# A change to a kernel

A Trainium2 kernel in raw Bass. Each change is traced through the code before it is run; then its result is given, and at the end why.

## The inputs

From the reference program:

~~~python
kernel_name = 'mk_hybrid_d1_jaxref_r8_7ec2b7'
~~~

The reference program's inputs, by name, type and shape:

~~~text
L0_attn_a_x: float32 [16, 512, 128]
L0_attn_a_W_qkv: float32 [384, 128]
L0_attn_a_b_qkv: float32 [384]
L0_attn_a_W_out: float32 [128, 128]
L0_attn_a_b_out: float32 [128]
L0_attn_a_W_gate: float32 [128, 128]
L0_attn_a_b_gate: float32 [128]
L0_attn_a_scale_gain: float32 [11, 16]
L0_attn_a_W_qscale: float32 [11, 8]
L0_attn_a_identity_bypass: float32 [16]
L0_attn_b_A: float32 [128, 128]
L0_attn_b_B: float32 [128, 128]
L0_attn_b_C: float32 [128, 128]
L0_attn_b_gamma: float32 [128]
L0_attn_b_beta: float32 [128]
L0_ffn_Wg: float32 [8, 128]
L0_ffn_W1: float32 [8, 128, 512]
L0_ffn_b1: float32 [8, 512]
L0_ffn_W2: float32 [8, 512, 128]
L0_ffn_b2: float32 [8, 128]
~~~

## The kernel

This version passes the check below. Parts that the changes do not touch are left out, as marked.

~~~python
from collections import namedtuple
from contextlib import ExitStack
import numpy as np
import concourse.bass as bass
from concourse import mybir
F32 = mybir.dt.float32
F32R = mybir.dt.float32r
I32 = mybir.dt.int32
ACT = mybir.ActivationFunctionType
ALU = mybir.AluOpType
X_AXIS = mybir.AxisListType.X
ds = bass.ds
P = 128
NB, NT, D, H, NS, NE, NH = 16, 512, 128, 16, 11, 8, 512
HD = D // H
TILES = NB * NT // P
TT = P // NB
CT = 32
CW = CT * NB
TPC = CW // P
CHUNKS = NT // CT
HC = NH // P
EPS = 1e-5
D4 = [0.4829629131445341, 0.8365163037378079, 0.2241438680420134, -0.1294095225512604]
PACK = 8
Job = namedtuple("Job", "units chunks tiles slots")
def job(first, second=()):
    units = [(0, c) for c in first] + [(1, c) for c in second]
    tiles = len(units) * TPC
    return Job(units, len(units), tiles, tiles + NE - 1)
JOB = [job(range(0, 4)), job(range(4, 7)), job(range(7, 10), range(0, 1)), job(range(10, 13), range(1, 2)),
       job(range(13, 15), range(2, 4)), job(range(15, 16), range(4, 6)), job((), range(6, 12)), job((), range(12, 16))]
JOBS = len(JOB)
CHUNKS_BEFORE = [sum(x.chunks for x in JOB[:n]) for n in range(JOBS + 1)]
TILES_BEFORE = [sum(x.tiles for x in JOB[:n]) for n in range(JOBS + 1)]
SLOTS_BEFORE = [sum(x.slots for x in JOB[:n]) for n in range(JOBS + 1)]
WORDS = [-(-x.slots // PACK) for x in JOB]
WORDS_BEFORE = [sum(WORDS[:n]) for n in range(JOBS + 1)]
PREPS, SLOTS = CHUNKS_BEFORE[JOBS], SLOTS_BEFORE[JOBS]
GT, ST = max(x.tiles for x in JOB), max(x.slots for x in JOB)
JOB_OF_PREP = [n for n, x in enumerate(JOB) for _ in range(x.chunks)]
JOB_OF_SLOT = [n for n, x in enumerate(JOB) for _ in range(x.slots)]
PASS_OF_PREP, CHUNK_OF_PREP = zip(*(u for x in JOB for u in x.units))
PREP_OF = {u: p for p, u in enumerate(u for x in JOB for u in x.units)}
W_RING, LATE_RING, X_RING, XN_RING = 3, 8, 4, 4
PE_PACE = 0.93
IDLE_US, FILL_US, FILL_SHARE, FREE_US = 0.5, 0.15, 0.65, 1.0
LATE_JOB = 6
LATE = CHUNKS_BEFORE[LATE_JOB]
SLOT_BANK = [4, 5, 2, 3]
WIDE_JOB = 4
WIDE = SLOTS_BEFORE[WIDE_JOB]
def place(s):
    if s < WIDE:
        return s % 2
    return [2, 3, WIDE % 2, 1 - WIDE % 2][(s - WIDE) % 4]
def parts(s):
    return HC if s >= WIDE else 2
def prior(s):
    return next((m for m in range(s - 1, max(s - 5, -1), -1) if place(m) == place(s)), -1)
def uses(s):
    return sum(1 for m in range(s + 1) if place(m) == place(s))
POW = [1 << m for m in range(9)]
TRI = [3 << m for m in range(8)]
PAD = CW
RING = 13
NPROD, NTERM = 7, 4
Shift = namedtuple("Shift", "g m steps")
def active(i):
    last = CT * (i + 1) - 1
    g0 = [m for m in range(8) if POW[m] <= last]
    g1 = [m for m in range(8) if TRI[m] <= last]
    return g0, g1, POW[8] <= last
def products(i):
    g0, g1, g2 = active(i)
    by_quadrant = [0, 2, 4, 6, 1, 3, 5, 7]
    out = [Shift(0, m, POW[m]) for m in by_quadrant if m in g0] + [Shift(1, m, TRI[m]) for m in by_quadrant if m in g1]
    return out + ([Shift(2, 0, POW[8])] if g2 else []) + [Shift(None, 0, 0)]
def terms(i):
    g0, g1, g2 = active(i)
    out = [Shift(None, 0, 0)] + [Shift(0, m, POW[m]) for m in g0] + [Shift(1, m, TRI[m]) for m in g1[::-1]]
    return out + ([Shift(2, 0, POW[8])] if g2 else [])
def batches(i):
    g0, g1, g2 = active(i)
    out, at = [], 0
    for ms in (g0, g1):
        for odd in range(2):
            n = len([m for m in ms if m % 2 == odd])
            out.append(range(at, at + n))
            at += n
    return [x for x in out if len(x)]
def batch_of(i, j):
    return next(b for b, x in enumerate(batches(i)) if j in x)
def last_batch(i, g):
    return max(b for b, x in enumerate(batches(i)) if products(i)[x[0]].g == g)
def farthest(shifts):
    return next(j for j, s in enumerate(shifts) if s.steps == TRI[7])
def halves(i, g):
    n = len(active(i)[g])
    return [min(4, n)] + ([n - 4] if n > 4 else [])
def last_term(i, g=None):
    return max(j for j, s in enumerate(terms(i)) if g is None or s.g == g)
def window(i, steps):
    at = CW * i - NB * steps
    return PAD + (at - RING * CW if at >= (RING - 1) * CW and i >= RING else at)
STATS_GROUP = [(0, 1), (1, 4), (4, 8), (8, 12), (12, 16)]
GROUP_OF = [r for r, (lo, hi) in enumerate(STATS_GROUP) for _ in range(lo, hi)]
LAST_READS = [("product", CHUNKS - 1, len(products(CHUNKS - 1)) - 1), ("term", CHUNKS - 1, last_term(CHUNKS - 1))]
def timeline():
    made, todo = {}, {}
    def piece(engine, what, n, k, us, rank, after, lands=0.15, bank0=None):
        us = us * PE_PACE if engine == "PE" else us
        todo[what, n, k] = [engine, us, rank, [x for x in after if x is not None], lands, bank0]
    def past(what, n, k=0):
        return (what, n, k) if n >= 0 else None
    URGENT, USUAL = 0.0, 1.0
    for i in range(CHUNKS):
        prods, sums = products(i), terms(i)
        n = len(prods)
        before = i - 1
        prods_before = products(before) if i else []
        nb = len(prods_before)
        g0, g1, g2 = active(i)
# ... lines 124 to 143 left out
        piece("ACT", "exp", i, 0, 3.3, USUAL, [("shift", i, 1)])
        piece("DVE", "gsum", i, 0, 0.88, USUAL, [("exp", i, 0)])
        piece("DVE", "grecip", i, 0, 0.55, USUAL, [("gsum", i, 0)])
        piece("DVE", "gmul", i, 0, 0.89, USUAL, [("grecip", i, 0)])
        for g in (0, 2, 1):
            if g < 2 or g2:
                piece("ACT", "scale", i, g, 1.1 if g < 2 else 0.25, USUAL, [("gmul", i, 0)])
        for k in range(TPC):
            piece("DVE", "wshift", i, k, 0.46, USUAL, [("scale", i, 0)])
        if g2:
            piece("DVE", "wshift", i, TPC, 0.32, USUAL, [("scale", i, 2)])
        for g in (1, 0, 2):
            if g < 2 or g2:
                free = [("low", before, 2 * g + h) for h in range(len(halves(before, g)))] if i and g < 2 else [] if g < 2 else \
                    [("spread", before, last_term(before, 2)) if i and active(before)[2] else None]
                piece("PE", "rows", i, g, 0.8, USUAL,
                      [("scale", i, 1) if g == 1 else ("wshift", i, TPC - 1 if g == 0 else TPC)] + free, bank0=1)
                piece("ACT", "rcopy", i, g, 0.62, USUAL, [("rows", i, g)], bank0=0)
        for j, s in enumerate(prods):
            free = [("reduce", i, batch_of(i, j - NPROD))] if j >= NPROD else []
            if j < NPROD:
                free = [("scale", i, 0), ("scale", i, 1), ("wshift", i, TPC - 1), ("rows", i, 0), ("rows", i, 1)]
                if g2:
                    free += [("rows", i, 2)]
            piece("DVE", "product", i, j, 0.76, USUAL,
                  [("qproj", i, 0), ("kcopy", i, 0), ("product", i, j - 1) if j else None] + free)
            if s.g == 2:
                piece("PE", "reduce2", i, 0, 1.0, USUAL,
                      [("product", i, j), ("reduce", i, last_batch(i, 1)), ("rcopy", i, 2)], bank0=1)
# ... lines 173 to 221 left out
        last = CHUNKS_BEFORE[n + 1] - 1
# ... lines 223 to 258 left out
        last = parts(s) - 1
# ... lines 260 to 298 left out
    can, free = {e: {} for e in engines}, {e: 0.0 for e in engines}
# ... lines 300 to 319 left out
        assert best is not None, [k for k in todo if k not in begin][:10]
        e, (at, _, _, key) = best
        _, us, _, _, lands, bank0 = todo[key]
# ... lines 323 to 329 left out
        made[key] = at + us + lands
# ... lines 331 to 341 left out
ORDER, PLACE, TURN, BEGIN, WORK = timeline()
# ... lines 343 to 346 left out
        what, n, k = key
        best = None
        for b, last in reader.items():
# ... lines 350 to 371 left out
FILL = fillings()
def nth(what, n, k=0):
    return PLACE[what, n, k] + 1
def taken_before(what, n, k=0):
    return TURN[what, n, k]
def in_turn(what, n, k=0):
    return TURN[what, n, k] + 1
C_ID, C_UP, C_SEL = 0, 128, 256
C_REV = C_SEL + 64
C_KT = C_REV + NE
C_SI = C_KT + GT
C_PW = C_SI + ST
C_KEPT = C_PW + ST
C_BLK = C_KEPT
C_HM = C_BLK + P
C_ESEL = C_HM + H
C_ALL = C_ESEL + 4 * P
# ... lines 389 to 405 left out
    def __init__(self, eng, sem):
        self.eng, self.sem, self.n = eng, sem, 0
    def done(self, ins):
        ins.then_inc(self.sem, 1)
        self.n += 1
        return self.n
    def wait(self, n=None):
        self.eng.wait_ge(self.sem, self.n if n is None else n)
def build(nc, a, consts, out):
    with ExitStack() as ctx:
        def sb(name, shape, dt=F32):
            return ctx.enter_context(nc.sbuf_tensor(name, shape, dt))
        def sem(name):
            return ctx.enter_context(nc.semaphore(name))
        xs = [nc.dram_tensor(f"sorted_x{f}", (ST * P, D), F32, kind="Internal").ap() for f in range(2)]
        ys = [nc.dram_tensor(f"sorted_y{f}", (ST * P, D), F32, kind="Internal").ap() for f in range(2)]
        X = sb("X", [P, TILES * D])
        K = sb("K", [P, PAD + RING * CW])
        V = sb("V", [P, PAD + RING * CW])
# ... lines 425 to 432 left out
        qkvb = sb("qkvb", [P, 4])
# ... lines 434 to 441 left out
        blkw = sb("blkw", [P, P])
# ... lines 443 to 455 left out
        xn = term[3]
        made = sb("made", [P, NPROD * CW])
        prod = [made[:, j * CW:(j + 1) * CW] for j in range(NPROD)]
        w = TPC * H * NS
        gains, gmax, gsum = made[:, 0:w], made[:, w:w + TPC * H], made[:, w + TPC * H:w + 2 * TPC * H]
        w8 = made[:, w + 2 * TPC * H:w + 3 * TPC * H]
        w01 = prod[2:4]
        wt = [sb(f"wt{g}", [P, CW]) for g in range(3)]
        spreads = [[sb(f"spreads{g}{h}", [P, CW], F32R) for h in range(2)] for g in range(2)]
        w1b = [sb(f"w1b{u}", [P, NH]) for u in range(W_RING)]
# ... lines 466 to 483 left out
        word = sb("word", [1, max(WORDS)])
        ntl, ctl, bas = sb("ntl", [P, NE]), sb("ctl", [P, NE]), sb("bas", [P, NE])
        slot_i = sb("slot_i", [P, TILES_BEFORE[JOBS]], I32)
        te_i = sb("te_i", [1, SLOTS], I32)
        te_p = sb("te_p", [1, WORDS_BEFORE[JOBS]], I32)
        rxn = [sb(f"rxn{u}", [P, CW]) for u in range(2)]
        hid = [sb(f"hid{u}", [P, CW]) for u in range(2)]
# ... lines 491 to 496 left out
        prow, orow = row[:, 0:H * NS], row[:, H * NS:H * NS + D]
        mqs = K[:, late:late + H * NS]
        zero = K[:, late + 2 * CW:late + 3 * CW]
        bank = [ctx.enter_context(nc.psum_tensor(f"bank{j}", [P, 512], F32)) for j in range(8)]
        names = """consts_in weights_in w2_in b2_in norm_in filled wT_psum mqs_ready m_psum softplus setup_done zeros_written
            dve_step act_step pool_step h0_zero bank0_filled bank0_taken
            x_stats x_moments xn_ready q_psum shifted exp_done gains_ready scaled w_shifted
            products_ready reduced packed high_ready low_ready spread_ready terms_ready terms_added gated resid
            p_stats p_moments p_xn chosen slots_ready tiles_ready
            x_turned x_turned_copy hidden_ready gelu_ready y_psum y_ready y_added
            r_stats r_moments r_xn r_xT_psum r_xT r_xb step_psum h_ready r_y r_sum r_stats2 r_moments2 r_xn2 r_out
            out_stored""".split()
        S = {n: sem(n) for n in names}
# ... lines 510 to 516 left out
        ident = cst[:, C_ID:C_ID + P]
        sel = [cst[:, C_SEL + 32 * s:C_SEL + 32 * s + 32] for s in range(2)]
        def x_dram(t, g):
            return t.rearrange("b (g t) d -> g t b d", t=TT)[g]
        def chunk_x(c):
            return X[:, c * CW:(c + 1) * CW]
        def tile(buf, k):
            return buf[:, k * P:(k + 1) * P]
        def by_dim(t):
            return t.rearrange("p (c d) -> p c d", d=D)
        def packed_experts(eng, n):
            words = range(WORDS_BEFORE[n], WORDS_BEFORE[n + 1])
            return [eng.value_load(te_p[:, x:x + 1], min_val=0, max_val=NE ** PACK - 1) for x in words]
        def expert(words, n, s):
            x = s - SLOTS_BEFORE[n]
            return (words[x // PACK] >> (3 * (x % PACK))) & (NE - 1)
        def first_matrix(n):
            late = n - SLOTS_BEFORE[LATE_JOB]
            if late < 0:
                return w1b[n % W_RING][:], w1_in[n % W_RING], 16 * (n // W_RING + 1)
            u = late % LATE_RING
            return K[:, u * NH:(u + 1) * NH], w1_late_in[u], 16 * (late // LATE_RING + 1)
        def normalised(p):
            return xnj[p % XN_RING] if p < LATE else V[:, (p - LATE) * CW:(p - LATE + 1) * CW]
        def of_part(n, k):
            return range(k * HC // parts(n), (k + 1) * HC // parts(n))
        def held(eng, value, top):
            return eng.snap(eng.to_reg(value), min_val=0, max_val=top)
        def tiles_scattered(n):
            return 16 * sum(JOB[m].tiles for m in range(n % 2, n + 1, 2))
        def stores_of_place(n, u):
            return 16 * sum(1 for s in range(SLOTS_BEFORE[n + 1]) if place(s) == u)
# ... lines 549 to 601 left out
        def _(pool):
# ... lines 603 to 608 left out
                def op(dst, x, y, o):
                    return nc.gpsimd.tensor_tensor(dst, x, y, o)
# ... lines 611 to 630 left out
            for what, n, k in ORDER["POOL"]:
# ... lines 632 to 660 left out
                elif what == "gather":
# ... lines 662 to 669 left out
                    nc.gpsimd.indirect_dma_start(
                        out=tile(back[p % 2], k % TPC), out_offset=None, in_=ys[n % 2][0:JOB[n].slots * P, :],
                        in_offset=bass.IndirectOffsetOnAxis(ap=slot_i[:, at:at + 1], axis=0)).then_inc(back_in[p % 2], 16)
                elif what == "rmom":
                    pool.wait_ge(S["r_stats"], nth("rstats", n))
# ... lines 675 to 683 left out
        def _(act):
            def load(dst, src):
                act.dma_start(dst, src).then_inc(S["weights_in"], 16)
            for j in range(3):
                load(wload[:, j * D:(j + 1) * D], a["W_qkv"][j * D:(j + 1) * D, :])
# ... lines 689 to 692 left out
            with nc.allow_non_contiguous_dma(reason="a few small vectors become columns"):
                load(qkvb[:, 0:3], a["b_qkv"].rearrange("(a p) -> p a", p=P))
                load(qkvb[:, 3:4], a["b_gate"].rearrange("(p a) -> p a", a=1))
                load(byp[:, 0:1], bass.AP(a["identity_bypass"].tensor, 0, [[1, H], [0, HD], [1, 1]]))
                load(srows.rearrange("s (h i) -> s h i", i=HD),
                     bass.AP(a["W_qscale"].tensor, 0, [[HD, NS], [0, H], [1, HD]]))
                load(prow.rearrange("a (h s) -> a h s", h=H), bass.AP(a["scale_gain"].tensor, 0, [[0, 1], [1, H], [H, NS]]))
            for j, n in enumerate(["gamma", "beta"]):
                act.dma_start(gbrow[:, j * D:(j + 1) * D], a[n].partition_broadcast(P)).then_inc(S["norm_in"], 16)
            act.dma_start(orow, a["b_out"].rearrange("(a d) -> a d", a=1)).then_inc(S["norm_in"], 16)
# ... lines 703 to 707 left out
            step.wait()
            nc.scalar.activation(byp[:, 3:4], byp[:, 2:3], ACT.Ln, bias=1.0).then_inc(S["softplus"], 1)
            act.wait_ge(S["setup_done"], 1)
            by_scale = gains.rearrange("p (c h s) -> p c s h", c=TPC, h=H)
            words, bias = {}, {}
            def normalise(dst, src, rs, nm, k):
                return nc.scalar.activation(tile(dst, k), tile(src, k), ACT.Identity, bias=nm, scale=rs)
            for what, n, k in ORDER["ACT"]:
                if what == "xnorm":
                    if k == 0:
                        act.wait_ge(S["x_moments"], nth("xmom", GROUP_OF[n]))
                        if n:
                            act.wait_ge(S["bank0_filled"], in_turn("xT", n - 1))
                        if n >= 2:
                            act.wait_ge(S["terms_added"], nth("add", n - 2, last_term(n - 2)))
                    at = n * TPC + k
                    normalise(xn, chunk_x(n), xrs[:, at:at + 1], xnm[:, at:at + 1], k).then_inc(S["xn_ready"], 1)
                elif what == "xcopy":
                    act.wait_ge(S["bank0_filled"], in_turn("xT", n))
                    if n:
                        act.wait_ge(S["q_psum"], nth("qproj", n - 1))
                    nc.scalar.activation(xnT[:], bank[0][:], ACT.Copy).then_inc(S["bank0_taken"], 1)
                elif what in ("kcopy", "vcopy"):
                    j, buf, made_from = (1, K, "kproj") if what == "kcopy" else (2, V, "vproj")
                    act.wait_ge(S["bank0_filled"], in_turn(made_from, n))
                    if n >= RING:
                        if what == "kcopy":
                            act.wait_ge(S["products_ready"], nth("product", n - 1, farthest(products(n - 1))))
                        else:
                            act.wait_ge(S["terms_ready"], nth("term", n - 1, farthest(terms(n - 1))))
# ... lines 738 to 741 left out
                    if n == RING - 1:
                        last = nc.scalar.activation(buf[:, 0:PAD], bank[0][:], ACT.Identity, bias=qkvb[:, j:j + 1])
                    last.then_inc(S["bank0_taken"], 1)
                elif what == "exp":
                    act.wait_ge(S["bank0_taken"], in_turn("logit", n, 1))
                    nc.scalar.activation(gains, gains, ACT.Exp).then_inc(S["exp_done"], 1)
                elif what == "scale":
                    act.wait_ge(S["gains_ready"], nth("gmul", n))
                    if k < 2:
                        ins = nc.scalar.activation(w01[k].rearrange("p (c m h) -> p c m h", c=TPC, h=H),
                                                   by_scale[:, :, 0:8, :], ACT.Copy, scale=D4[1] if k == 0 else D4[3])
                    else:
                        ins = nc.scalar.activation(w8.rearrange("p (c h) -> p c h", c=TPC), by_scale[:, :, 8, :],
                                                   ACT.Copy, scale=D4[1])
                    ins.then_inc(S["scaled"], 1)
                elif what == "rcopy":
                    act.wait_ge(S["bank0_filled"], in_turn("rows", n, k))
                    if n and k < 2:
                        act.wait_ge(S["low_ready"], max(nth("low", n - 1, 2 * k + h) for h in range(len(halves(n - 1, k)))))
                    elif n and active(n - 1)[2]:
                        act.wait_ge(S["spread_ready"], nth("spread", n - 1, last_term(n - 1, 2)))
                    h = P if k < 2 else H
                    nc.scalar.activation(wt[k][0:h, :], bank[0][0:h, :], ACT.Copy).then_inc(S["bank0_taken"], 1)
                elif what == "high":
                    g, h = divmod(k, 2)
                    act.wait_ge(S["packed"], nth("pack", n, g))
                    if n:
                        act.wait_ge(S["spread_ready"], nth("spread", n - 1, last_term(n - 1, g)))
                    own = slice(64 * h, 64 * h + H * halves(n, g)[h])
                    nc.scalar.activation(spreads[g][h][own, :], wt[g][own, :], ACT.Copy).then_inc(S["high_ready"], 1)
                elif what == "tanh":
                    act.wait_ge(S["bank0_filled"], in_turn("gatep", n))
                    if n:
                        act.wait_ge(S["gated"], nth("gate", n - 1))
                    nc.scalar.activation(th[:], bank[0][:], ACT.Tanh, scale=0.5, bias=halfgb[:]).then_inc(S["bank0_taken"], 1)
                elif what == "pnorm":
                    if k == 0:
# ... lines 779 to 787 left out
                elif what == "pcopy":
                    act.wait_ge(S["bank0_filled"], in_turn("pT", n))
                    nc.scalar.activation(pxT[:], bank[0][:], ACT.Copy).then_inc(S["bank0_taken"], 1)
                elif what == "turned":
                    act.wait_ge(S["x_turned"], nth("turn", n))
# ... lines 793 to 833 left out
        def _(pe):
# ... lines 835 to 846 left out
            def columns(dst, src):
                for c in range(TPC):
                    last = nc.tensor.transpose(tile(dst, c), tile(src, c), ident)
                return last
            words, second = {}, {}
            for what, n, k in ORDER["PE"]:
# ... lines 853 to 860 left out
                if (what, n, k) in TURN and taken_before(what, n, k):
                    pe.wait_ge(S["bank0_taken"], taken_before(what, n, k))
                if what == "xT":
                    pe.wait_ge(S["xn_ready"], nth("xnorm", n, TPC - 1))
                    columns(bank[0], xn).then_inc(S["bank0_filled"], 1)
                elif what in ("kproj", "vproj", "gatep"):
                    j = {"kproj": 1, "vproj": 2, "gatep": 3}[what]
                    pe.wait_ge(S["bank0_taken"], in_turn("xT", n))
                    nc.tensor.matmul(bank[0][:], tile(projT, j), xnT[:], start=True, stop=True).then_inc(S["bank0_filled"], 1)
                elif what == "qproj":
                    pe.wait_ge(S["bank0_taken"], in_turn("xT", n))
                    if n:
                        pe.wait_ge(S["products_ready"], nth("product", n - 1, len(products(n - 1)) - 1))
                    nc.tensor.matmul(bank[1][:], tile(projT, 0), xnT[:], start=True, stop=True).then_inc(S["q_psum"], 1)
                elif what == "logit":
                    pe.wait_ge(S["bank0_taken"], in_turn("xT", n))
                    for c in range(2):
                        dst = bank[0][:, c * H * NS:(c + 1) * H * NS]
                        nc.tensor.matmul(dst, tile(xnT, 2 * k + c), mlog[:], start=True, stop=False)
                        last = nc.tensor.matmul(dst, ones_r[0:96, :], prior_rows, start=False, stop=True)
                    last.then_inc(S["bank0_filled"], 1)
                elif what == "rows":
                    if k == 1:
                        pe.wait_ge(S["scaled"], nth("scale", n, 1))
                    else:
                        pe.wait_ge(S["w_shifted"], nth("wshift", n, TPC - 1 if k == 0 else TPC))
                    for c in range(TPC):
                        if k < 2:
                            last = nc.tensor.transpose(tile(bank[0], c), tile(w01[k], c), ident)
                        else:
                            last = nc.tensor.transpose(bank[0][0:H, c * P:(c + 1) * P], w8[:, c * H:(c + 1) * H], ident)
                    last.then_inc(S["bank0_filled"], 1)
                elif what == "reduce":
                    batch = batches(n)[k]
                    pe.wait_ge(S["products_ready"], nth("product", n, batch[-1]))
                    if k == 0 and n:
                        pe.wait_ge(S["terms_ready"], nth("term", n - 1, last_term(n - 1)))
                    for j in batch:
                        s = products(n)[j]
                        q, odd = divmod(s.m, 2)
                        last = nc.tensor.matmul(bank[2 + s.g][32 * q:32 * q + 32, :], sel[odd], prod[j % NPROD],
                                                start=(odd == 0), stop=(odd == 1 or s.m + 1 not in active(n)[s.g]))
                    last.then_inc(S["reduced"], 1)
                elif what == "reduce2":
                    j = len(products(n)) - 2
                    pe.wait_ge(S["products_ready"], nth("product", n, j))
                    nc.tensor.matmul(bank[0][0:32, :], sel[0], prod[j % NPROD], start=True, stop=True).then_inc(
                        S["bank0_filled"], 1)
                elif what == "spread":
                    s = terms(n)[k]
                    dst = bank[2 + k % 2]
                    if k == 0:
                        j = len(products(n)) - 1
                        pe.wait_ge(S["products_ready"], nth("product", n, j))
                    if k < 2:
                        pe.wait_ge(S["packed"], nth("pack", n, k))
                    else:
                        pe.wait_ge(S["terms_ready"], nth("term", n, k - 2))
                    if s.g is None:
                        nc.tensor.matmul(dst[:], blkw[:], prod[j % NPROD], start=True, stop=True).then_inc(S["spread_ready"], 1)
                    elif s.g == 2:
                        pe.wait_ge(S["bank0_taken"], in_turn("reduce2", n))
                        nc.tensor.matmul(dst[:], esel[0:H, 0:P].bitcast(F32), wt[2][0:H, :], start=True, stop=True).then_inc(
                            S["spread_ready"], 1)
                    else:
                        if s.m in (0, 4) or s.g == 1:
                            pe.wait_ge(S["low_ready"], nth("low", n, 2 * s.g + s.m // 4))
                        nc.tensor.matmul(dst[:], tile(esel, s.m % 4), spreads[s.g][s.m // 4][:], start=True,
                                         stop=True).then_inc(S["spread_ready"], 1)
                elif what == "out":
                    pe.wait_ge(S["gated"], nth("gate", n))
                    for c in range(TPC):
                        nc.tensor.matmul(tile(bank[0], c), tile(acc, c), outT[:], start=True, stop=False)
                        last = nc.tensor.matmul(tile(bank[0], c), ones_r[0:96, :], out_rows, start=False, stop=True)
                    last.then_inc(S["bank0_filled"], 1)
                elif what == "pT":
                    pe.wait_ge(S["p_xn"], nth("pnorm", n, TPC - 1))
                    columns(bank[0], normalised(n)).then_inc(S["bank0_filled"], 1)
                elif what == "plog":
                    pe.wait_ge(S["bank0_taken"], in_turn("pT", n))
                    for c in range(TPC):
                        last = nc.tensor.matmul(bank[0][:, c * NE:(c + 1) * NE], tile(pxT, c), wgT[:], start=True, stop=True,
                                                skip_group_check=True)
                    last.then_inc(S["bank0_filled"], 1)
                elif what == "counts":
                    x = JOB[n].tiles * NE
# ... lines 947 to 1016 left out
        def _(dve):
            V_ = nc.vector
            step = Steps(dve, S["dve_step"])
            def statistics(src, raw, ready):
                for c in range(TPC):
                    last = V_.bn_stats(raw[:, 6 * c:6 * c + 6], tile(src, c))
                last.then_inc(ready, 1)
            def by_expert(t):
                return t.rearrange("p (g e) -> p g e", e=NE)
# ... lines 1026 to 1033 left out
            V_.memset(hid[1][:, CW - NB:CW], 0.0).then_inc(S["h0_zero"], 1)
            dve.wait_ge(S["consts_in"], 48)
            V_.tensor_copy(esel[:], eload)
            dve.wait_ge(S["filled"], 1)
            dve.wait_ge(S["weights_in"], 16 * 15)
            V_.tensor_scalar(halfgb[:], qkvb[:, 3:4], 0.5, None, ALU.mult)
            dve.wait_ge(S["wT_psum"], 1)
            V_.tensor_tensor(mqs.rearrange("p (h s) -> p h s", h=H),
                             bload[:, P:P + H].unsqueeze(2).broadcast_to([P, H, NS]),
                             bank[2][:, 64:64 + NS].unsqueeze(1).broadcast_to([P, H, NS]), ALU.mult).then_inc(S["mqs_ready"], 1)
            V_.tensor_copy(projT[:], bank[0][:])
            V_.tensor_scalar(outT[:], bank[1][:, 0:D], 0.5, None, ALU.mult)
# ... lines 1046 to 1067 left out
            step.done(V_.tensor_tensor(rest, rest, mid, ALU.subtract))
            step.wait()
            V_.tensor_copy(rows_of[64:65, :], rest).then_inc(S["setup_done"], 1)
            g3 = gains.rearrange("p (ch s) -> p ch s", s=NS)
            by_scale = gains.rearrange("p (c h s) -> p c s h", c=TPC, h=H)
            w0v = w01[0].rearrange("p (c m h) -> p c m h", c=TPC, h=H)
            half, hs = 2 * H * NS, 2 * H
            words, summed = {}, {}
            for what, n, k in ORDER["DVE"]:
                if what == "xstats":
                    r = GROUP_OF[n]
                    at = (n - STATS_GROUP[r][0]) * TPC * 6
                    dve.wait_ge(x_in[n % 4], 16 * TPC * (n // 4 + 1))
                    if r and n == STATS_GROUP[r][0]:
                        dve.wait_ge(S["x_moments"], nth("xmom", r - 1))
                    statistics(chunk_x(n), xraw[:, at:at + TPC * 6], S["x_stats"])
                elif what == "shift":
                    dve.wait_ge(S["bank0_filled"], in_turn("logit", n, k))
                    if n and k == 0:
                        dve.wait_ge(S["reduced"], nth("reduce", n - 1, last_batch(n - 1, 1)))
                        dve.wait_ge(S["spread_ready"], nth("spread", n - 1, 0))
                    lv = bank[0][:, 0:half].rearrange("p (ch s) -> p ch s", s=NS)
                    top = gmax[:, k * hs:(k + 1) * hs]
                    step.done(V_.tensor_reduce(top, lv, X_AXIS, ALU.max))
                    step.wait()
                    V_.tensor_tensor(g3[:, k * hs:(k + 1) * hs, :], lv, top.unsqueeze(2).broadcast_to([P, hs, NS]),
                                     ALU.subtract).then_inc(S["bank0_taken"], 1)
                elif what == "gsum":
                    dve.wait_ge(S["exp_done"], nth("exp", n))
                    summed[n] = step.done(V_.tensor_reduce(gsum, g3, X_AXIS, ALU.add))
                elif what == "grecip":
                    step.wait(summed[n])
                    summed[n] = step.done(V_.reciprocal(gmax, gsum))
                elif what == "gmul":
                    step.wait(summed[n])
                    V_.tensor_tensor(g3, g3, gmax.unsqueeze(2).broadcast_to([P, TPC * H, NS]), ALU.mult).then_inc(
                        S["gains_ready"], 1)
                elif what == "wshift":
                    dve.wait_ge(S["scaled"], nth("scale", n, 0 if k < TPC else 2))
                    if k < TPC:
                        dst, src = w0v[:, k, 1:8, :], by_scale[:, k, 0:7, :]
                    else:
                        dst, src = w8.rearrange("p (c h) -> p c h", c=TPC), by_scale[:, :, 7, :]
                    V_.scalar_tensor_tensor(out=dst, in0=src, scalar=D4[2], in1=dst, op0=ALU.mult, op1=ALU.add).then_inc(
                        S["w_shifted"], 1)
                elif what == "product":
                    if k == 0:
                        dve.wait_ge(S["q_psum"], nth("qproj", n))
                        dve.wait_ge(S["bank0_taken"], in_turn("kproj", n))
                        dve.wait_ge(S["w_shifted"], nth("wshift", n, TPC if active(n)[2] else TPC - 1))
                        dve.wait_ge(S["scaled"], max(nth("scale", n, g) for g in range(3 if active(n)[2] else 2)))
                        if active(n)[2]:
                            dve.wait_ge(S["bank0_filled"], in_turn("rows", n, 2))
                    if k == 2:
                        dve.wait_ge(S["bank0_filled"], max(in_turn("rows", n, 0), in_turn("rows", n, 1)))
                    if k >= NPROD:
                        dve.wait_ge(S["reduced"], nth("reduce", n, batch_of(n, k - NPROD)))
                    at = window(n, products(n)[k].steps)
                    V_.scalar_tensor_tensor(out=prod[k % NPROD], in0=bank[1][:], scalar=qkvb[:, 0:1], in1=K[:, at:at + CW],
                                            op0=ALU.add, op1=ALU.mult).then_inc(S["products_ready"], 1)
                elif what == "pack":
                    h = H * len(active(n)[k])
                    dve.wait_ge(S["reduced"], nth("reduce", n, last_batch(n, k)))
                    dve.wait_ge(S["bank0_taken"], in_turn("rows", n, k))
                    V_.tensor_tensor(wt[k][0:h, :], bank[2 + k][0:h, :], wt[k][0:h, :], ALU.mult).then_inc(S["packed"], 1)
                elif what == "pack2":
                    dve.wait_ge(S["bank0_filled"], in_turn("reduce2", n))
                    dve.wait_ge(S["bank0_taken"], in_turn("rows", n, 2))
                    V_.tensor_tensor(wt[2][0:H, :], bank[0][0:H, :], wt[2][0:H, :], ALU.mult).then_inc(S["bank0_taken"], 1)
                elif what == "low":
                    g, h = divmod(k, 2)
# ... lines 1139 to 1141 left out
                    V_.tensor_tensor(spreads[g][h][other, :], wt[g][own, :], spreads[g][h][own, :].bitcast(F32),
                                     ALU.subtract).then_inc(S["low_ready"], 1)
                elif what == "term":
                    dve.wait_ge(S["spread_ready"], nth("spread", n, k))
                    if k == 0:
                        dve.wait_ge(S["bank0_taken"], in_turn("vproj", n))
                        if n:
                            dve.wait_ge(S["terms_added"], nth("add", n - 1, last_term(n - 1)))
                    if k == 3 and n + 1 < CHUNKS:
                        dve.wait_ge(S["bank0_filled"], in_turn("xT", n + 1))
                    if k >= NTERM:
                        dve.wait_ge(S["terms_added"], nth("add", n, max(1, k - NTERM)))
# ... lines 1154 to 1163 left out
                    V_.tensor_tensor(chunk_x(n), chunk_x(n), bank[0][:], ALU.add).then_inc(S["bank0_taken"], 1)
# ... lines 1165 to 1177 left out
                    V_.tensor_copy(lg[:, q * x:(q + 1) * x], bank[0][:, 0:x]).then_inc(S["bank0_taken"], 1)
# ... lines 1179 to 1197 left out
                    V_.tensor_copy(cnt[:, 0:2 * x], bank[0][:, 0:2 * x]).then_inc(S["bank0_taken"], 1)
# ... lines 1199 to 1291 left out
_ARGS = {
# ... lines 1293 to 1299 left out
def kernel(**inputs):
# ... lines 1301 to 1304 left out
    for short, name in _ARGS.items():
        arr = np.ascontiguousarray(inputs[name])
        arrays[f"in_{short}"] = arr
        args[short] = nc.dram_tensor(f"in_{short}", arr.shape, mybir.dt.from_np(arr.dtype), kind="ExternalInput").ap()
    arrays["in_consts"] = constants()
    consts = nc.dram_tensor("in_consts", (P, C_ALL), F32, kind="ExternalInput").ap()
    out = nc.dram_tensor("out_x", (NB, NT, D), F32, kind="ExternalOutput").ap()
# ... lines 1312 to 1315 left out
~~~

## The check

Each version is built for the chip and then run in the instruction-level simulator with its race detector on. The run must end, and the outputs must be finite and agree with the reference within bounds. A version can fail by a data race, a semaphore race, a deadlock, NaN or inf, wrong values, a read of memory that it has not written, or a refusal by the build. The simulator fills memory that was never written with NaN and refuses most reads of bytes that still belong to an earlier tile.

## Change 1, to the kernel above

~~~diff
--- before.py
+++ after.py
@@ -65,6 +65,7 @@
 PAD = CW
 RING = 13
 NPROD, NTERM = 7, 4
+GAINS_OVERWRITTEN = (5, 6)
 Shift = namedtuple("Shift", "g m steps")
 def active(i):
     last = CT * (i + 1) - 1
@@ -89,6 +90,8 @@
             out.append(range(at, at + n))
             at += n
     return [x for x in out if len(x)]
+def product_buffer(j):
+    return (j + 2) % NPROD
 def batch_of(i, j):
     return next(b for b, x in enumerate(batches(i)) if j in x)
 def last_batch(i, g):
@@ -144,27 +147,17 @@
         piece("ACT", "exp", i, 0, 3.3, USUAL, [("shift", i, 1)])
         piece("DVE", "gsum", i, 0, 0.88, USUAL, [("exp", i, 0)])
         piece("DVE", "grecip", i, 0, 0.55, USUAL, [("gsum", i, 0)])
-        piece("DVE", "gmul", i, 0, 0.89, USUAL, [("grecip", i, 0)])
-        for g in (0, 2, 1):
-            if g < 2 or g2:
-                piece("ACT", "scale", i, g, 1.1 if g < 2 else 0.25, USUAL, [("gmul", i, 0)])
-        for k in range(TPC):
-            piece("DVE", "wshift", i, k, 0.46, USUAL, [("scale", i, 0)])
-        if g2:
-            piece("DVE", "wshift", i, TPC, 0.32, USUAL, [("scale", i, 2)])
+        piece("DVE", "gmul", i, 0, 1.31, USUAL, [("grecip", i, 0)])
         for g in (1, 0, 2):
             if g < 2 or g2:
                 free = [("low", before, 2 * g + h) for h in range(len(halves(before, g)))] if i and g < 2 else [] if g < 2 else \
                     [("spread", before, last_term(before, 2)) if i and active(before)[2] else None]
-                piece("PE", "rows", i, g, 0.8, USUAL,
-                      [("scale", i, 1) if g == 1 else ("wshift", i, TPC - 1 if g == 0 else TPC)] + free, bank0=1)
+                piece("PE", "rows", i, g, [2.4, 0.8, 2.0][g], USUAL, [("gmul", i, 0)] + free, bank0=1)
                 piece("ACT", "rcopy", i, g, 0.62, USUAL, [("rows", i, g)], bank0=0)
         for j, s in enumerate(prods):
             free = [("reduce", i, batch_of(i, j - NPROD))] if j >= NPROD else []
-            if j < NPROD:
-                free = [("scale", i, 0), ("scale", i, 1), ("wshift", i, TPC - 1), ("rows", i, 0), ("rows", i, 1)]
-                if g2:
-                    free += [("rows", i, 2)]
+            if j in GAINS_OVERWRITTEN:
+                free = [("rows", i, 0), ("rows", i, 1)] + ([("rows", i, 2)] if g2 else [])
             piece("DVE", "product", i, j, 0.76, USUAL,
                   [("qproj", i, 0), ("kcopy", i, 0), ("product", i, j - 1) if j else None] + free)
             if s.g == 2:
@@ -456,10 +449,12 @@
         xn = term[3]
         made = sb("made", [P, NPROD * CW])
         prod = [made[:, j * CW:(j + 1) * CW] for j in range(NPROD)]
-        w = TPC * H * NS
-        gains, gmax, gsum = made[:, 0:w], made[:, w:w + TPC * H], made[:, w + TPC * H:w + 2 * TPC * H]
-        w8 = made[:, w + 2 * TPC * H:w + 3 * TPC * H]
-        w01 = prod[2:4]
+        w = TPC * H * (NS + 1)
+        gains_tile = [made[:, c * H * (NS + 1):(c + 1) * H * (NS + 1)] for c in range(TPC)]
+        all_gains = made[:, 0:w].rearrange("p (c s h) -> p c s h", c=TPC, h=H)
+        gains, no_gains = all_gains[:, :, 1:NS + 1, :], all_gains[:, :, 0, :]
+        gmax, gsum = made[:, w:w + TPC * H], made[:, w + TPC * H:w + 2 * TPC * H]
+        ratio = sb("ratio", [P, P])
         wt = [sb(f"wt{g}", [P, CW]) for g in range(3)]
         spreads = [[sb(f"spreads{g}{h}", [P, CW], F32R) for h in range(2)] for g in range(2)]
         w1b = [sb(f"w1b{u}", [P, NH]) for u in range(W_RING)]
@@ -484,7 +479,7 @@
         word = sb("word", [1, max(WORDS)])
         ntl, ctl, bas = sb("ntl", [P, NE]), sb("ctl", [P, NE]), sb("bas", [P, NE])
         slot_i = sb("slot_i", [P, TILES_BEFORE[JOBS]], I32)
-        te_i = sb("te_i", [1, SLOTS], I32)
+        te_i = wt[2][64:65, 0:SLOTS].bitcast(I32)
         te_p = sb("te_p", [1, WORDS_BEFORE[JOBS]], I32)
         rxn = [sb(f"rxn{u}", [P, CW]) for u in range(2)]
         hid = [sb(f"hid{u}", [P, CW]) for u in range(2)]
@@ -500,7 +495,7 @@
         bank = [ctx.enter_context(nc.psum_tensor(f"bank{j}", [P, 512], F32)) for j in range(8)]
         names = """consts_in weights_in w2_in b2_in norm_in filled wT_psum mqs_ready m_psum softplus setup_done zeros_written
             dve_step act_step pool_step h0_zero bank0_filled bank0_taken
-            x_stats x_moments xn_ready q_psum shifted exp_done gains_ready scaled w_shifted
+            x_stats x_moments xn_ready q_psum shifted exp_done gains_ready
             products_ready reduced packed high_ready low_ready spread_ready terms_ready terms_added gated resid
             p_stats p_moments p_xn chosen slots_ready tiles_ready
             x_turned x_turned_copy hidden_ready gelu_ready y_psum y_ready y_added
@@ -696,7 +691,7 @@
                 load(byp[:, 0:1], bass.AP(a["identity_bypass"].tensor, 0, [[1, H], [0, HD], [1, 1]]))
                 load(srows.rearrange("s (h i) -> s h i", i=HD),
                      bass.AP(a["W_qscale"].tensor, 0, [[HD, NS], [0, H], [1, HD]]))
-                load(prow.rearrange("a (h s) -> a h s", h=H), bass.AP(a["scale_gain"].tensor, 0, [[0, 1], [1, H], [H, NS]]))
+                load(prow, bass.AP(a["scale_gain"].tensor, 0, [[0, 1], [1, H * NS]]))
             for j, n in enumerate(["gamma", "beta"]):
                 act.dma_start(gbrow[:, j * D:(j + 1) * D], a[n].partition_broadcast(P)).then_inc(S["norm_in"], 16)
             act.dma_start(orow, a["b_out"].rearrange("(a d) -> a d", a=1)).then_inc(S["norm_in"], 16)
@@ -708,7 +703,6 @@
             step.wait()
             nc.scalar.activation(byp[:, 3:4], byp[:, 2:3], ACT.Ln, bias=1.0).then_inc(S["softplus"], 1)
             act.wait_ge(S["setup_done"], 1)
-            by_scale = gains.rearrange("p (c h s) -> p c s h", c=TPC, h=H)
             words, bias = {}, {}
             def normalise(dst, src, rs, nm, k):
                 return nc.scalar.activation(tile(dst, k), tile(src, k), ACT.Identity, bias=nm, scale=rs)
@@ -745,15 +739,6 @@
                 elif what == "exp":
                     act.wait_ge(S["bank0_taken"], in_turn("logit", n, 1))
                     nc.scalar.activation(gains, gains, ACT.Exp).then_inc(S["exp_done"], 1)
-                elif what == "scale":
-                    act.wait_ge(S["gains_ready"], nth("gmul", n))
-                    if k < 2:
-                        ins = nc.scalar.activation(w01[k].rearrange("p (c m h) -> p c m h", c=TPC, h=H),
-                                                   by_scale[:, :, 0:8, :], ACT.Copy, scale=D4[1] if k == 0 else D4[3])
-                    else:
-                        ins = nc.scalar.activation(w8.rearrange("p (c h) -> p c h", c=TPC), by_scale[:, :, 8, :],
-                                                   ACT.Copy, scale=D4[1])
-                    ins.then_inc(S["scaled"], 1)
                 elif what == "rcopy":
                     act.wait_ge(S["bank0_filled"], in_turn("rows", n, k))
                     if n and k < 2:
@@ -761,7 +746,7 @@
                     elif n and active(n - 1)[2]:
                         act.wait_ge(S["spread_ready"], nth("spread", n - 1, last_term(n - 1, 2)))
                     h = P if k < 2 else H
-                    nc.scalar.activation(wt[k][0:h, :], bank[0][0:h, :], ACT.Copy).then_inc(S["bank0_taken"], 1)
+                    nc.scalar.activation(wt[k][0:h, :], bank[0][0:h, :], ACT.Copy, scale=D4[3] if k == 1 else D4[1]).then_inc(S["bank0_taken"], 1)
                 elif what == "high":
                     g, h = divmod(k, 2)
                     act.wait_ge(S["packed"], nth("pack", n, g))
@@ -880,15 +865,15 @@
                         last = nc.tensor.matmul(dst, ones_r[0:96, :], prior_rows, start=False, stop=True)
                     last.then_inc(S["bank0_filled"], 1)
                 elif what == "rows":
-                    if k == 1:
-                        pe.wait_ge(S["scaled"], nth("scale", n, 1))
-                    else:
-                        pe.wait_ge(S["w_shifted"], nth("wshift", n, TPC - 1 if k == 0 else TPC))
+                    pe.wait_ge(S["gains_ready"], nth("gmul", n))
                     for c in range(TPC):
-                        if k < 2:
-                            last = nc.tensor.transpose(tile(bank[0], c), tile(w01[k], c), ident)
+                        own, one_less = (gains_tile[c][:, x:x + (P if k < 2 else H)] for x in ((H, 0) if k < 2 else (9 * H, 8 * H)))
+                        if k == 1:
+                            last = nc.tensor.transpose(tile(bank[0], c), own, ident)
                         else:
-                            last = nc.tensor.transpose(bank[0][0:H, c * P:(c + 1) * P], w8[:, c * H:(c + 1) * H], ident)
+                            dst = bank[0][0:P if k == 0 else H, c * P:(c + 1) * P]
+                            nc.tensor.matmul(dst, own, ident, start=True, stop=False)
+                            last = nc.tensor.matmul(dst, one_less, ratio[:], start=False, stop=True)
                     last.then_inc(S["bank0_filled"], 1)
                 elif what == "reduce":
                     batch = batches(n)[k]
@@ -898,13 +883,13 @@
                     for j in batch:
                         s = products(n)[j]
                         q, odd = divmod(s.m, 2)
-                        last = nc.tensor.matmul(bank[2 + s.g][32 * q:32 * q + 32, :], sel[odd], prod[j % NPROD],
+                        last = nc.tensor.matmul(bank[2 + s.g][32 * q:32 * q + 32, :], sel[odd], prod[product_buffer(j)],
                                                 start=(odd == 0), stop=(odd == 1 or s.m + 1 not in active(n)[s.g]))
                     last.then_inc(S["reduced"], 1)
                 elif what == "reduce2":
                     j = len(products(n)) - 2
                     pe.wait_ge(S["products_ready"], nth("product", n, j))
-                    nc.tensor.matmul(bank[0][0:32, :], sel[0], prod[j % NPROD], start=True, stop=True).then_inc(
+                    nc.tensor.matmul(bank[0][0:32, :], sel[0], prod[product_buffer(j)], start=True, stop=True).then_inc(
                         S["bank0_filled"], 1)
                 elif what == "spread":
                     s = terms(n)[k]
@@ -917,7 +902,7 @@
                     else:
                         pe.wait_ge(S["terms_ready"], nth("term", n, k - 2))
                     if s.g is None:
-                        nc.tensor.matmul(dst[:], blkw[:], prod[j % NPROD], start=True, stop=True).then_inc(S["spread_ready"], 1)
+                        nc.tensor.matmul(dst[:], blkw[:], prod[product_buffer(j)], start=True, stop=True).then_inc(S["spread_ready"], 1)
                     elif s.g == 2:
                         pe.wait_ge(S["bank0_taken"], in_turn("reduce2", n))
                         nc.tensor.matmul(dst[:], esel[0:H, 0:P].bitcast(F32), wt[2][0:H, :], start=True, stop=True).then_inc(
@@ -1034,11 +1019,12 @@
             V_.memset(hid[1][:, CW - NB:CW], 0.0).then_inc(S["h0_zero"], 1)
             dve.wait_ge(S["consts_in"], 48)
             V_.tensor_copy(esel[:], eload)
+            V_.tensor_scalar(ratio[:], ident, D4[2] / D4[1], None, ALU.mult)
             dve.wait_ge(S["filled"], 1)
             dve.wait_ge(S["weights_in"], 16 * 15)
             V_.tensor_scalar(halfgb[:], qkvb[:, 3:4], 0.5, None, ALU.mult)
             dve.wait_ge(S["wT_psum"], 1)
-            V_.tensor_tensor(mqs.rearrange("p (h s) -> p h s", h=H),
+            V_.tensor_tensor(mqs.rearrange("p (s h) -> p h s", h=H),
                              bload[:, P:P + H].unsqueeze(2).broadcast_to([P, H, NS]),
                              bank[2][:, 64:64 + NS].unsqueeze(1).broadcast_to([P, H, NS]), ALU.mult).then_inc(S["mqs_ready"], 1)
             V_.tensor_copy(projT[:], bank[0][:])
@@ -1068,10 +1054,11 @@
             step.done(V_.tensor_tensor(rest, rest, mid, ALU.subtract))
             step.wait()
             V_.tensor_copy(rows_of[64:65, :], rest).then_inc(S["setup_done"], 1)
-            g3 = gains.rearrange("p (ch s) -> p ch s", s=NS)
-            by_scale = gains.rearrange("p (c h s) -> p c s h", c=TPC, h=H)
-            w0v = w01[0].rearrange("p (c m h) -> p c m h", c=TPC, h=H)
             half, hs = 2 * H * NS, 2 * H
+            def all_scales(t, tiles):
+                return t.rearrange("p (c h) -> p c h", h=H).unsqueeze(2).broadcast_to([P, tiles, NS, H])
+            def by_head(t):
+                return t.rearrange("p c s h -> p c h s")
             words, summed = {}, {}
             for what, n, k in ORDER["DVE"]:
                 if what == "xstats":
@@ -1086,44 +1073,32 @@
                     if n and k == 0:
                         dve.wait_ge(S["reduced"], nth("reduce", n - 1, last_batch(n - 1, 1)))
                         dve.wait_ge(S["spread_ready"], nth("spread", n - 1, 0))
-                    lv = bank[0][:, 0:half].rearrange("p (ch s) -> p ch s", s=NS)
+                    lv = bank[0][:, 0:half].rearrange("p (c s h) -> p c s h", s=NS, h=H)
                     top = gmax[:, k * hs:(k + 1) * hs]
-                    step.done(V_.tensor_reduce(top, lv, X_AXIS, ALU.max))
-                    step.wait()
-                    V_.tensor_tensor(g3[:, k * hs:(k + 1) * hs, :], lv, top.unsqueeze(2).broadcast_to([P, hs, NS]),
-                                     ALU.subtract).then_inc(S["bank0_taken"], 1)
+                    if k == 0:
+                        V_.memset(no_gains, 0.0)
+                    step.done(V_.tensor_reduce(top.rearrange("p (c h) -> p c h", h=H), by_head(lv), X_AXIS, ALU.max))
+                    step.wait()
+                    V_.tensor_tensor(gains[:, 2 * k:2 * k + 2], lv, all_scales(top, 2), ALU.subtract).then_inc(S["bank0_taken"], 1)
                 elif what == "gsum":
                     dve.wait_ge(S["exp_done"], nth("exp", n))
-                    summed[n] = step.done(V_.tensor_reduce(gsum, g3, X_AXIS, ALU.add))
+                    summed[n] = step.done(V_.tensor_reduce(gsum.rearrange("p (c h) -> p c h", h=H), by_head(gains), X_AXIS, ALU.add))
                 elif what == "grecip":
                     step.wait(summed[n])
                     summed[n] = step.done(V_.reciprocal(gmax, gsum))
                 elif what == "gmul":
                     step.wait(summed[n])
-                    V_.tensor_tensor(g3, g3, gmax.unsqueeze(2).broadcast_to([P, TPC * H, NS]), ALU.mult).then_inc(
-                        S["gains_ready"], 1)
-                elif what == "wshift":
-                    dve.wait_ge(S["scaled"], nth("scale", n, 0 if k < TPC else 2))
-                    if k < TPC:
-                        dst, src = w0v[:, k, 1:8, :], by_scale[:, k, 0:7, :]
-                    else:
-                        dst, src = w8.rearrange("p (c h) -> p c h", c=TPC), by_scale[:, :, 7, :]
-                    V_.scalar_tensor_tensor(out=dst, in0=src, scalar=D4[2], in1=dst, op0=ALU.mult, op1=ALU.add).then_inc(
-                        S["w_shifted"], 1)
+                    V_.tensor_tensor(gains, gains, all_scales(gmax, TPC), ALU.mult).then_inc(S["gains_ready"], 1)
                 elif what == "product":
                     if k == 0:
                         dve.wait_ge(S["q_psum"], nth("qproj", n))
                         dve.wait_ge(S["bank0_taken"], in_turn("kproj", n))
-                        dve.wait_ge(S["w_shifted"], nth("wshift", n, TPC if active(n)[2] else TPC - 1))
-                        dve.wait_ge(S["scaled"], max(nth("scale", n, g) for g in range(3 if active(n)[2] else 2)))
-                        if active(n)[2]:
-                            dve.wait_ge(S["bank0_filled"], in_turn("rows", n, 2))
-                    if k == 2:
-                        dve.wait_ge(S["bank0_filled"], max(in_turn("rows", n, 0), in_turn("rows", n, 1)))
+                    if k in GAINS_OVERWRITTEN:
+                        dve.wait_ge(S["bank0_filled"], max(in_turn("rows", n, g) for g in range(3 if active(n)[2] else 2)))
                     if k >= NPROD:
                         dve.wait_ge(S["reduced"], nth("reduce", n, batch_of(n, k - NPROD)))
                     at = window(n, products(n)[k].steps)
-                    V_.scalar_tensor_tensor(out=prod[k % NPROD], in0=bank[1][:], scalar=qkvb[:, 0:1], in1=K[:, at:at + CW],
+                    V_.scalar_tensor_tensor(out=prod[product_buffer(k)], in0=bank[1][:], scalar=qkvb[:, 0:1], in1=K[:, at:at + CW],
                                             op0=ALU.add, op1=ALU.mult).then_inc(S["products_ready"], 1)
                 elif what == "pack":
                     h = H * len(active(n)[k])
~~~

### Trace

1. The diff, in its order.
   - Adds `GAINS_OVERWRITTEN = (5, 6)` and `product_buffer(j) = (j + 2) % NPROD`.
   - Timeline: drops the `scale` and `wshift` pieces. `rows` depends on `gmul`, and only products 5 and 6 depend on `rows`.
   - SBUF: `all_gains` is a view with 12 slots of 16 heads per tile, the first slot being `no_gains`. `ratio` is new, and `w8` and `w01` go.
   - `te_i` becomes row 64 of `wt[2]`.
   - The semaphores `scaled` and `w_shifted` go.
   - `prow` loads contiguously, and `mqs` is written in (s h) order.
   - ACT: `scale` goes, and `rcopy` gains a scale factor.
   - PE: `rows` uses matmul pairs for k = 0 and 2. `reduce`, `reduce2` and `spread` index by `product_buffer`.
   - DVE: writes `ratio`; new views for `shift`, `gsum` and `gmul`; fewer waits in `product`.

2. Layout of `made`. It has 7 * 512 = 3584 columns. `w = 4*16*12 = 768`, `gmax` is 768:832 and `gsum` 832:896. Everything sits in buffers 0 and 1 (0:1024). `product_buffer` gives j=0→2, 1→3, 2→4, 3→5, 4→6, 5→0, 6→1. So exactly products 5 and 6 are the first to overwrite the gains, and `GAINS_OVERWRITTEN` matches. The smallest chunk (i=0) has 5+4+1 = 10 products, so both always exist.

3. Space. `ratio` adds 512 bytes per partition. SLOTS = 128 + 7*8 = 184, so dropping the separate `te_i` frees about 736. The net is not growth.

4. Is the arithmetic of `rows` the same? For k=0, `own` is columns 16:144 (scales 0..7) and `one_less` is 0:128 (the zero slot, then scales 0..6). The pair gives own.T + (D4[2]/D4[1]) * one_less.T, and `rcopy` multiplies by D4[1]. The old result was D4[1]*g[s] + D4[2]*g[s-1], with no second part at s=0. For k=2, `own` is 144:160 (scale 8) and `one_less` 128:144 (scale 7): the old `w8`. For k=1 it is a plain transpose, times D4[3]. Output row 16*m+h is unchanged, so the values agree.

5. PSUM in `rows`. Each tile's group is `start=True, stop=False` and then `start=False, stop=True`, closed before the next tile's `start`. The next `start` clears bits over the bank and leaves the finished data. Tile c writes columns 128c to 128c+127. No group is open when another starts.

6. Logit order. The old `prow` read h + 16*s into (h s), so memory is (s h), and a contiguous load of 176 gives (s h). `mqs` is written through "p (s h) -> p h s", with the same operands in p h s shape. `lv` takes 352 columns as c=2, s=11, h=16. The maximum over `by_head(lv)` reduces s into [P,2,16], and `all_scales(top, 2)` is [P,2,11,16], equal to `lv` and to `gains[:, 2*k:2*k+2]`. For `gmul` the shape is [P,4,11,16] on all three. These have at most three free dimensions. The order agrees wherever it is printed; the full `mlog` setup is partly left out.

7. The zero slot. Products 5, 12 and so on write buffer 0, so zeros must be restored every chunk. `if k == 0: V_.memset(no_gains, 0.0)` does that after the waits on `reduced` and `spread_ready`. `exp` and `gmul` touch slots 1..11 only. PE reads the zeros after `gains_ready`, which comes from a later DVE instruction than the memset, with `step.wait()` between.

8. `ratio` has a writer: DVE after `consts_in`, from `ident`. The first PE read is in `rows` 0, after `gains_ready`, itself behind `setup_done` through ACT's `exp`. Both operands are fp32 in SBUF, legal for PE.

9. Can products 5 and 6 destroy gains still being read? They wait for `bank0_filled` at the largest turn among rows 0, 1 and, where active, 2. The increment is on the last matmul or transpose, and matmuls complete in order. `gsum` and `gmul` lie before `rows` through `gains_ready`. From k = 7 on, buffer k equals buffer k-7, and the wait on `batch_of(n, k - NPROD)` covers its reader.

10. Shift of the next chunk overwrites buffers 0 and 1. Readers there are reduces, closed by `reduced` at the last batch, and `spread` 0, closed by `spread_ready`. Does `reduce2` read there? Chunks 8..11 have 17 products, j=15 → buffer 3; chunks 12..15 have 18, j=16 → buffer 4. Not the gains.

11. Removed waits: `w_shifted`, `scaled`, and `bank0_filled` at k=0 and k=2. They also ordered product 0 behind this chunk's `shift`, and so behind the earlier chunk's readers. Now product (n,0) has `q_psum` and `bank0_taken` of kproj. Chunk 4 has 8+6+1 = 15 products; its last, j=14, sits in buffer 2, read by `spread(4,0)`. Product (5,0) writes buffer 2. What orders them? `q_psum` comes from qproj(5); if `spread(4,0)` precedes it in `ORDER["PE"]`, in-order matmul completion closes it. Otherwise a DVE `shift(5,0)` or `term(4,0)` ahead of the product closes it through `spread_ready`.

12. The same question for `reduce2`: product (9,1) writes buffer 3, read by `reduce2` of chunk 8; product (13,2) writes buffer 4, read by chunk 12's. It is closed by, for example, `reduce2` before qproj of the next chunk on PE, before kproj in bank 0's turns, or `pack2` before the product on DVE. The ordinary reduces become ready before the last product, which qproj waits for: `pe.wait_ge(S["products_ready"], nth("product", n - 1, len(products(n - 1)) - 1))`. The order among pieces ready together is chosen by `timeline()`, whose relevant pieces and ranks are left out. Nothing printed shows a bad order; this stays open.

13. `te_i` in `wt[2][64:65, ...]`: `rcopy`, `pack2` and `spread` touch `wt[2]` rows 0:16 only. 184 ≤ 512 columns, and partition 64 is a legal start. Its writers and readers are left out, so whether an instruction pairs it with a second SBUF input at partition 0 cannot be seen. The Trainium skill's VectorE page says some two-input operations are refused when the start partitions differ.

14. Deadlock? Each new wait (`gains_ready` in `rows`, `bank0_filled` in products 5 and 6) has a matching dependency in the timeline, so the generated orders respect it. No printed instruction still waits on the removed semaphores.

15. Weighing. The arithmetic, layout, zero slot and gains lifetime close. The riskiest new access is the early write by products 0 to 4 of the next chunk over buffers read by `spread` 0 and `reduce2`. The printed guard is `dve.wait_ge(S["q_psum"], nth("qproj", n))` with PE order, sufficient if the generated order puts those readers first. Next comes the partition of `te_i`. Neither is shown to fail, so the forecast is a pass, with a data race as the main alternative.

Verdict before the run: it passes the check (chance of passing: 66 in 100).

### Result

The version failed with a data race.

~~~text
RaceCondition: Single-core race (core 0)
READ(made) without proper synchronization with prior op WRITE(made) which is DVE instruction #598, but this READ is only synchronized with DVE instructions through #593.
Prior Instruction I-31981 : DVE TensorScalarPtr out=[dt.float32@made_set+1536:[[3584, 128], [1, 512]]] in=[dt.float32@bank1_set:[[512, 128], [1, 512]], dt.float32@qkvb_set:[[4, 128], [1, 1]], dt.float32@K_set+5056:[[7168, 128], [1, 512]]] op0=AluOpType.add reverse0=False op1=AluOpType.mult reverse1=False apply_transpose=False is_tensor_scalar_addr=False is_scalar_tensor_tensor=True is_tensor_tensor_scan=False negate_second_output=False  update:S[products_ready]++1
Current Instruction I-18802 :  PE Matmult wait:S[products_ready]>=127 out=[dt.float32@bank0_set:[[512, 32], [1, 512]]] in=[dt.float32@made_set+1536:[[3584, 128], [1, 512]], dt.float32@cst_set+256:[[414, 128], [1, 32]]] start_tensor_calc=True stop_tensor_calc=True tile_size=(128, 32) tile_position=(0, 0)  update:S[bank0_filled]++1
~~~

## Trying a fix

Step 12 found it: offset 1536 is buffer 3, wait 127 is product (8,15), and `K_set+5056` identifies product (9,1), DVE #598. PE `reduce2` of chunk 8 is synchronized only through DVE #593. The repair also guards step 11's `spread` 0 and the ordinary reduces.

~~~diff
--- before.py
+++ after.py
@@ -157,4 +157,8 @@
         for j, s in enumerate(prods):
             free = [("reduce", i, batch_of(i, j - NPROD))] if j >= NPROD else []
+            if i and j == 0:
+                free = [("reduce", before, last_batch(before, 1)), ("spread", before, 0)]
+                if active(before)[2]:
+                    free += [("reduce2", before, 0)]
             if j in GAINS_OVERWRITTEN:
                 free = [("rows", i, 0), ("rows", i, 1)] + ([("rows", i, 2)] if g2 else [])
@@ -1094,4 +1098,9 @@
                         dve.wait_ge(S["q_psum"], nth("qproj", n))
                         dve.wait_ge(S["bank0_taken"], in_turn("kproj", n))
+                        if n:
+                            dve.wait_ge(S["reduced"], nth("reduce", n - 1, last_batch(n - 1, 1)))
+                            dve.wait_ge(S["spread_ready"], nth("spread", n - 1, 0))
+                            if active(n - 1)[2]:
+                                dve.wait_ge(S["bank0_filled"], in_turn("reduce2", n - 1))
                     if k in GAINS_OVERWRITTEN:
                         dve.wait_ge(S["bank0_filled"], max(in_turn("rows", n, g) for g in range(3 if active(n)[2] else 2)))
~~~

Product 0 now waits for every reader of the previous chunk's product buffers, and DVE order carries that to the later products. The same dependencies enter `timeline()`, so the generated orders should respect them; no printed dependency of those readers needs the next chunk's products. The changed order could expose a wait missing in left-out lines, and the left-out users of `te_i` may run only later. Those risks weigh less than the closed race. Chance of passing: 80 in 100.

The patched version passed the check.

The run confirms that the guarded reads of `made` are ordered and that the new schedule builds and ends; the patched version was not run on a chip. The patch cures the fault. Product 0 gives up its overlap with the previous chunk's last readers. Neither the `reduce` wait nor the `spread` wait is shown to be needed. The forecast's "run only later", about users of `te_i`, guesses at left-out lines.

## Why change 1 failed

The deciding rule is in the code and the message: before one engine rewrites a buffer that another engine reads, it must be ordered behind that read, here by a wait that covers it. `q_psum` and `bank0_taken` of kproj do not imply that `reduce2` has read, because the printed waits of `qproj` are for the copy of `xT` and for the products, which are the writes, and the wait on kproj covers only the turns of bank 0 up to kproj.

Before the change, the timeline made `rows` (n,2) depend on `("spread", before, last_term(before, 2))`. Both run on PE, so that spread comes first in its order, and it waits for the turn of `reduce2` of its own chunk, n - 1. The old wait at k = 0 on rows 2 therefore covered `reduce2` of the previous chunk. The change keeps that dependency of `rows` but makes only products 5 and 6 wait for `rows`, so products 0 to 4 lost the cover.

The Trainium skill's architecture page says engines run in parallel and meet only through semaphores, so a chip could multiply product (9,1) in place of (8,15) (not run).

The trace in hindsight. Step 12 named the exact pair, "product (9,1) writes buffer 3, read by `reduce2` of chunk 8", then closed with "Nothing printed shows a bad order; this stays open". It needed a wait or a timeline dependency that forces the order, and those printed for the product hold none.

Its sentence on the ordinary reduces holds but does not carry over to `reduce2`, which has `bank0=1` and depends on `rcopy`, so it can lag behind qproj, which uses bank 1.

Step 11 listed the removed waits but credited them only with ordering product 0 behind `shift` and what `shift` awaits. The waits of `shift` on `reduced` and on `spread` 0 do not cover `reduce2`; the step missed the chain through rows 2 that did.

Step 15 called this place sufficient "if the generated order puts those readers first" and forecast a pass. The patched version puts that order into both the timeline and the product's waits.

To carry over. When a change removes an engine's waits and lets it write a ring of buffers earlier, list every reader of each buffer across the iteration boundary and name a remaining wait that implies the read is done; a wait on a neighbouring instruction counts only if its place after that read is forced.
